# A change to a kernel

A Trainium2 kernel in Tile. Each change is traced through the code before it is run; then its result is given, and at the end why.

## The inputs

From the reference program:

~~~python
kernel_name = 'mk_conv_seq_d2_conv_nchw512_f4ee38'
~~~

The reference program's inputs, by name, type and shape:

~~~text
x: float32 [8, 512, 32, 32]
L0_conv_gn_weight: float32 [512]
L0_conv_gn_bias: float32 [512]
L0_conv_w_qkv: float32 [1536, 512]
L0_conv_b_qkv: float32 [1536]
L0_conv_w_proj: float32 [512, 512]
L0_conv_b_proj: float32 [512]
L1_conv_gamma: float32 [512]
L1_conv_beta: float32 [512]
L1_conv_q_w: float32 [512, 512]
L1_conv_q_b: float32 [512]
L1_conv_k_w: float32 [512, 512]
L1_conv_k_b: float32 [512]
L1_conv_v_w: float32 [512, 512]
L1_conv_v_b: float32 [512]
L1_conv_p_w: float32 [512, 512]
L1_conv_p_b: float32 [512]
~~~

## The kernel

This version passes the check below. Parts that the changes do not touch are left out, as marked.

~~~python
from contextlib import ExitStack
import concourse.bass as bass
import concourse.tile as tile
from concourse import mybir
from concourse.bass import ds, ts
from concourse.masks import make_identity
from concourse._compat import with_exitstack
F32 = mybir.dt.float32
I32 = mybir.dt.int32
AF = mybir.ActivationFunctionType
ALU = mybir.AluOpType
AX = mybir.AxisListType
P = 128
EPS = 1e-5
ORDER = (1, 5, 2, 6, 7, 3, 4)
NBIG = 32
RECIPROCALS_MIN, RECIPROCALS_MAX = 1e-20, 1e20
PARAMS = ["gn_w0", "gn_b0", "bq0", "bk0", "bv0", "bp0", "gn_w1", "gn_b1", "bq1", "bk1", "bv1", "bp1"]
@with_exitstack
def two_attention_blocks_kernel(
    ctx: ExitStack,
    tc: tile.TileContext,
# ... lines 23 to 27 left out
):
    nc = tc.nc
    B, C, T = x.shape
    KC = C // P
    HT = T // 2
    NS = T // P
    const = ctx.enter_context(tc.tile_pool(name="const", bufs=1))
    small = ctx.enter_context(tc.tile_pool(name="small", bufs=3))
    par = const.tile([P, 4 * len(PARAMS)], F32, name="par")
    nc.scalar.dma_start(par, params)
    gm = const.tile([P, 2, P], F32, name="gm")
    nc.scalar.dma_start(gm, gmat.rearrange("l p m -> p l m"))
    ident = const.tile([P, P], F32, name="ident")
    make_identity(nc, ident)
    ones = const.tile([P, P], F32, name="ones")
    nc.vector.memset(ones, 1.0)
    mhalf = const.tile([P, KC], F32, name="mhalf")
    nc.vector.memset(mhalf, -0.5)
    low_recs = const.tile([P, 2, P], F32, name="low_recs")
    nc.vector.memset(low_recs, 1.0)
    all_recs = const.tile([P, 2, P], F32, name="all_recs")
    nc.gpsimd.memset(all_recs, 0.0)
    def matmul(*args, **kw):
        tc.keep_in_program_order(nc.tensor.matmul(*args, **kw))
    def transpose(*args):
        tc.keep_in_program_order(nc.tensor.transpose(*args))
    def pcols(name):
        i = 4 * PARAMS.index(name)
        return par[:, i : i + 4]
    def pcol(name, c):
        return pcols(name)[:, c : c + 1]
    ubias = const.tile([P, KC], F32, name="ubias")
    obias = [const.tile([P, KC], F32, name=f"obias{i}") for i in range(2)]
    dram = ctx.enter_context(tc.tile_pool(name="dram", bufs=1, space=bass.MemoryType.DRAM))
    products = {n: dram.tile([C, C], F32, name=f"product_{n}") for n in "mz"}
    weights = {"q": w[0], "k": w[1], "v": w[2], "p": w[3], **products}
    class GroupNorm:
        def __init__(self, layer, uid, pinned=False):
            self.layer, self.uid, self.pinned = layer, uid, pinned
            self.mv = small.tile([P, KC, 2], F32, tag="mv", name=f"mv_{uid}")
            self.st = [None] * KC
        def half_stats(self, c, half, xh):
            if self.st[c] is None:
                self.st[c] = small.tile([P, 2, 6], F32, tag="bnst", bufs=8, name=f"bnst_{self.uid}_{c}")
            stats = nc.vector.bn_stats(self.st[c][:, half, :], xh)
            if self.pinned:
                tc.keep_in_program_order(stats)
        def end_stats(self, c):
            nc.vector.bn_aggr(self.mv[:, c, :], self.st[c])
        def stats(self, c, xt):
            for i in range(2):
                self.half_stats(c, i, xt[:, ts(i, HT)])
            self.end_stats(c)
        def group_mean(self, ps):
            mean, var = self.mv[:, :, 0], self.mv[:, :, 1]
            matmul(ps, gm[:, self.layer, :], mean, start=True, stop=True)
            self.gmean = small.tile([P, KC], F32, tag="gmean", name=f"gmean_{self.uid}")
            nc.vector.tensor_copy(self.gmean, ps)
            d = small.tile([P, KC], F32, tag="d", name=f"d_{self.uid}")
            nc.vector.tensor_sub(d, mean, self.gmean)
            d2 = small.tile([P, KC], F32, tag="d2", name=f"d2_{self.uid}")
            nc.vector.tensor_mul(d2, d, d)
            self.dv = small.tile([P, KC], F32, tag="dv", name=f"dv_{self.uid}")
            nc.vector.tensor_add(self.dv, d2, var)
        def affine(self, ps):
            matmul(ps, gm[:, self.layer, :], self.dv, start=True, stop=True)
            ve = small.tile([P, KC], F32, tag="ve", name=f"ve_{self.uid}")
            nc.vector.tensor_scalar(ve, ps, EPS, None, ALU.add)
            rstd = small.tile([P, KC], F32, tag="rstd", name=f"rstd_{self.uid}")
            nc.gpsimd.tensor_tensor(rstd, ve, mhalf, ALU.pow)
            self.s = small.tile([P, KC], F32, tag="s", bufs=4, name=f"s_{self.uid}")
            nc.gpsimd.tensor_tensor(self.s, rstd, pcols(f"gn_w{self.layer}"), ALU.mult)
            ms = small.tile([P, KC], F32, tag="ms", name=f"ms_{self.uid}")
            nc.gpsimd.tensor_tensor(ms, self.gmean, self.s, ALU.mult)
            self.b = small.tile([P, KC], F32, tag="b", bufs=4, name=f"b_{self.uid}")
            nc.gpsimd.tensor_tensor(self.b, pcols(f"gn_b{self.layer}"), ms, ALU.subtract)
        def apply(self, engine, dst, src, c):
            s, b = self.s[:, c : c + 1], self.b[:, c : c + 1]
            if engine is nc.scalar:
                tc.keep_in_program_order(nc.scalar.activation(dst, src, AF.Identity, bias=b, scale=s))
            else:
                engine.tensor_scalar(dst, src, s, b, ALU.mult, ALU.add)
    def left_sums(lo, hi, s124, add, sub):
        n = len(lo)
        s1, s2, s4 = ([f(j) for j in range(n)] for f in s124)
        a11, a21, a12, a22 = [l[0] for l in lo], [l[1] for l in lo], [h[0] for h in hi], [h[1] for h in hi]
        steps = [lambda j=j: add(s1[j], a21[j], a22[j]) for j in range(n)]
        steps += [lambda j=j: sub(s2[j], s1[j], a11[j]) for j in range(n)]
        steps += [lambda j=j: sub(a21[j], a11[j], a21[j]) for j in range(n)]
        steps += [lambda j=j: sub(s4[j], a12[j], s2[j]) for j in range(n)]
        return {1: a11, 2: a12, 3: s4, 4: a22, 5: s1, 6: s2, 7: a21}, steps
    def right_sums(lo, hi, t124, sub):
        n = len(lo)
        t1, t2, t4 = ([f(j) for j in range(n)] for f in t124)
        b11, b12, b21, b22 = [l[0] for l in lo], [l[1] for l in lo], [h[0] for h in hi], [h[1] for h in hi]
        steps = [lambda j=j: sub(t1[j], b12[j], b11[j]) for j in range(n)]
        steps += [lambda j=j: sub(t2[j], b22[j], t1[j]) for j in range(n)]
        steps += [lambda j=j: sub(b12[j], b22[j], b12[j]) for j in range(n)]
        steps += [lambda j=j: sub(t4[j], b21[j], t2[j]) for j in range(n)]
        return {1: b11, 2: b21, 3: b22, 4: t4, 5: t1, 6: t2, 7: b12}, steps
    def main_path(ctx):
        big = ctx.enter_context(tc.tile_pool(name="big", bufs=NBIG))
        wpool = ctx.enter_context(tc.tile_pool(name="wpool", bufs=3))
        upool = ctx.enter_context(tc.tile_pool(name="upool", bufs=1))
        rpool = ctx.enter_context(tc.tile_pool(name="rpool", bufs=2))
        rowpool = ctx.enter_context(tc.tile_pool(name="rows", bufs=3, space=bass.MemoryType.DRAM))
        spool = ctx.enter_context(tc.tile_pool(name="spill", bufs=2, space=bass.MemoryType.DRAM))
        ps_acc = ctx.enter_context(tc.tile_pool(name="ps_acc", bufs=2, space=bass.MemoryType.PSUM))
        def big_tile(name, shape=(P, T)):
            return big.tile(list(shape), F32, tag="big", name=name)
        def pair_tile(name):
            return big_tile(name, (P, 2, HT))
        def acc_tile(name):
            return ps_acc.tile([P, HT], F32, tag="acc", name=name)
        ps_pools = []
        ps_stack = ctx.enter_context(ExitStack())
        def psum_pools(stage, bufs):
            finish()
            ps_stack.close()
            ps_pools[:] = [
                ps_stack.enter_context(
                    tc.tile_pool(name=f"ps_{stage}_{n}", bufs=bufs, space=bass.MemoryType.PSUM)
                ) for n in "abc"
            ]
        def load_x(b, c, what):
            t = big_tile(f"{what}_{b}_{c}")
            nc.sync.dma_start(t, x[b, c * P : (c + 1) * P, :])
            return t
        background = []
        def run_background(n):
            for _ in range(min(n, len(background))):
                background.pop(0)()
        tail = []
        def finish():
            while tail:
                tail.pop(0)()
        def wino(uid, mm, done, middle=(6, 2, 5, 7), hooks=(), after=(), back=2):
# ... lines 165 to 167 left out
            def u_tile(what, i):
                return upool.tile([P, HT], F32, tag=f"{what}{i}", bufs=2 if what == "t" else 1, name=f"{what}{i}_{uid}")
            def upper(t, i, what):
                t[i] = u_tile(what, i)
                nc.vector.tensor_add(t[i], ps["b", i], t1[i])
            def step(p):
                n = bank[p]
                for i in range(2):
                    start = (n, i) not in ps
                    if start:
                        ps[n, i] = ps_pools["abc".index(n)].tile([P, HT], F32, tag="ps", name=f"ps{n}{i}_{uid}")
# ... lines 179 to 198 left out
            for p in middle:
                step(p)
            tail.extend([lambda: step(4), lambda: step(3), *after])
        wdram = {n: dram.tile([P, 7, 2, C // 2], F32, name=f"sums_{n}") for n in weights}
        def weight_factors(t):
            return {p: t[:, ORDER.index(p), :, :] for p in range(1, 8)}
        def prepare(n):
            t = wpool.tile([P, 7, 2, C // 2], F32, tag="w", name=f"prepare_{n}")
            half = lambda kh, mh: weights[n][ts(kh, C // 2), ts(mh, C // 2)].rearrange("(k p) m -> p k m", p=P)
            f = weight_factors(t)
            for p, kh, mh in ((1, 0, 0), (7, 0, 1), (4, 1, 1), (2, 1, 0)):
                nc.sync.dma_start(f[p], half(kh, mh))
            _, steps = left_sums(
                [(f[1], f[7])], [(f[2], f[4])], (lambda j: f[5], lambda j: f[6], lambda j: f[3]),
                lambda *a: tc.keep_in_program_order(nc.vector.tensor_add(*a)),
                lambda *a: tc.keep_in_program_order(nc.vector.tensor_sub(*a)),
            )
            return t, steps
        def keep(n, t):
            nc.sync.dma_start(wdram[n], t)
        wdram2 = {n: dram.tile([P, 7, 7, P], F32, name=f"sums2_{n}") for n in "qkm"}
        def keep2(n, t):
            u = wpool.tile([P, 4, 7, P], F32, tag="w", name=f"prepare2_{n}")
            quarter = lambda k, i: t[:, :, k, ts(i, P)]
            a11, a21, a12, a22 = quarter(0, 0), quarter(0, 1), quarter(1, 0), quarter(1, 1)
            s1, s2, s3, s4 = (u[:, i, :, :] for i in range(4))
            for dst, x, y, op in (
                (s1, a21, a22, ALU.add), (s2, s1, a11, ALU.subtract), (s3, a11, a21, ALU.subtract),
                (s4, a12, s2, ALU.subtract),
            ):
                tc.keep_in_program_order(nc.gpsimd.tensor_tensor(dst, x, y, op))
            for j, f in enumerate((a11, a12, s4, a22, s1, s2, s3)):
                nc.sync.dma_start(wdram2[n][:, :, j, :], f)
# ... lines 232 to 237 left out
        def load_weight():
            if uses:
                n = uses.pop(0)
                t = wpool.tile([P, 7 * C], F32, tag="w", name=f"w_{n[0]}_{len(uses)}")
                if isinstance(n, tuple):
                    t = t.rearrange("p (i j m) -> p i j m", i=4, j=7)
                    i = n[1]
                    t = t[:, : 4 - i]
                    nc.sync.dma_start(t, wdram2[n[0]][:, 4 * i : 4 + 3 * i])
                else:
                    t = t.rearrange("p (i k m) -> p i k m", i=7, k=2)
                    nc.sync.dma_start(t, wdram[n])
                loaded.append((n, t))
        def weight_part(n):
            name, t = loaded.pop(0)
            assert name == n
            return t
        def weight(n):
            return weight_factors(weight_part(n))
        def image_factors(h, uid, sub=nc.vector.tensor_sub):
            tiles = [pair_tile(f"t{i}_{uid}") for i in (1, 2, 4)]
            halves = lambda t: (t[:, :HT], t[:, HT:])
            return right_sums(
                [halves(t) for t in h[:2]], [halves(t) for t in h[2:]],
                [lambda j, t=t: t[:, j, :] for t in tiles], sub,
            )
        def by_channel(wf, hf, uid, done, **kw):
            def mm(p, i, ps, start):
                for k in range(2):
                    matmul(ps, wf[p][:, k, ts(i, P)], hf[p][k], start=start and k == 0, stop=k == 1, skip_group_check=True)
            wino(uid, mm, done, **kw)
        def by_token(wf, hf, name, **kw):
            out = [big_tile(f"{name}_{j}", (P, 2, C)) for j in range(NS // 2)]
            def mm(p, i, ps, start):
                for jj in range(2):
                    for k in range(2):
                        matmul(
                            ps[:, ts(jj, C // 2)], hf[p][k][:, ts(2 * i + jj, P)], wf[p][:, k, :],
                            start=start and (jj, k) == (0, 0), stop=(jj, k) == (1, 1), skip_group_check=True,
                        )
            def done(i, r, c, ps, u):
                dst = out[2 * c + i][:, :, ts(r, C // 2)]
                src = ps.rearrange("p (a b) -> p a b", a=2)
                if u is None:
                    nc.scalar.copy(dst, src)
                else:
                    nc.vector.tensor_add(dst, src, u.rearrange("p (a b) -> p a b", a=2))
            wino(name, mm, done, **kw)
            return out
        def biased(out, bias):
            def done(i, r, c, ps, u):
                oc = 2 * r + i
                dst = out[oc][:, ts(c, HT)]
                if u is None:
                    nc.scalar.activation(dst, ps, AF.Identity, bias=bias[:, oc : oc + 1])
                else:
                    nc.vector.scalar_tensor_tensor(dst, ps, bias[:, oc : oc + 1], u, ALU.add, ALU.add)
            return done
        def channel_tiles(name):
            return [big_tile(f"{name}_{c}") for c in range(KC)]
        def conv(wf, hf, bias, name, **kw):
            out = channel_tiles(name)
            by_channel(wf, hf, name, biased(out, bias), **kw)
            return out
        def inner_factors(hf, uid, pin=lambda ins: ins):
            f, steps = {}, []
            for p in ORDER:
                t = big_tile(f"inner{p}_{uid}", (P, 4, 2 * P))
                t1, t2, t3, t4 = (t[:, i, :] for i in range(4))
                b11, b12, b21, b22 = (hf[p][k][:, ts(i, 2 * P)] for k in range(2) for i in range(2))
                f[p] = {1: b11, 2: b21, 3: b22, 4: t4, 5: t1, 6: t2, 7: t3}
                def make(ops=((t1, b12, b11), (t2, b22, t1), (t3, b22, b12), (t4, b21, t2))):
                    for dst, x, y in ops:
                        pin(nc.gpsimd.tensor_tensor(dst, x, y, ALU.subtract))
                steps.append(make)
            return f, steps
        def conv2(n, f, bias, name, hooks=(), after=(), late=None):
            out = channel_tiles(name)
            hooks = list(hooks)
            def blocks(places, r, cc):
                if len(places) == 2 and places[0][0] == places[1][0] and places[0][1] < places[1][1]:
                    t = out[2 * places[0][0] + r].rearrange("p (c q n) -> p c q n", c=2, q=2)
                    return [t[:, :, cc, :]]
                return [
                    out[2 * i + r].rearrange("p (c q n) -> p c q n", c=2, q=2)[:, c : c + 1, cc, :] for i, c in places
                ]
            def add(dst, ps, x):
                n = max(len(dst), len(x))
                for i in range(n):
                    d = dst[i] if len(dst) == n else dst[0][:, i : i + 1, :]
                    nc.vector.tensor_add(d, ps[:, i : i + 1, :] if n > 1 else ps, x[i] if len(x) == n else x[0][:, i : i + 1, :])
            def more(dst, x, y, r, cc):
                (d,), (x,), (y,) = (blocks([at], r, cc) for at in (dst, x, y))
                nc.gpsimd.tensor_tensor(d, x, y, ALU.add)
            def biased_half(i, c):
                if bias is not None:
                    for r in range(2):
                        oc = 2 * i + r
                        t = out[oc][:, ts(c, HT)]
                        tc.keep_in_program_order(nc.scalar.activation(t, t, AF.Identity, bias=bias[:, oc : oc + 1]))
            def pair(s, products, y, x, final):
# ... lines 339 to 341 left out
                def bank(n):
                    ps[n] = ps_pools["abc".index(n)].tile([P, 2, 2 * P], F32, tag="ps", name=f"ps{n}_{name}_{s}")[:, :k, :]
                def keep_tmp(what, tag):
                    tmp[what] = upool.tile([P, 2, 2 * P], F32, tag=f"{tag}{s % 2}", name=f"{what}_{name}_{s}")[:, :k, :]
                    return tmp[what]
                def mm(n, j, start):
                    for i, p in enumerate(products):
                        matmul(
                            ps[n][:, i, :], w[:, i, j - 1, :], f[p][j], start=start and i == 0, stop=True, skip_group_check=True
                        )
                def step(j):
                    if j == 1:
                        bank("a")
                        mm("a", 1, True)
                        bank("b")
                        nc.scalar.copy(ps["b"], ps["a"])
                    elif j == 6:
# ... lines 359 to 361 left out
                        else:
                            add([keep_tmp("u2", "u")], ps["b"], blocks(x, 0, 1))
                            extra(0, 1, True, False)
                    elif j == 2:
                        mm("a", 2, False)
# ... lines 367 to 369 left out
                        else:
                            add(blocks(y, 0, 0), ps["a"], blocks(x, 0, 0))
                            extra(0, 0, True, True)
                    elif j == 5:
                        bank("c")
                        mm("c", 5, True)
                        if x is None:
                            nc.scalar.copy(keep_tmp("c5", "w"), ps["c"])
                        else:
                            add([keep_tmp("c5", "w")], ps["c"], blocks(x, 1, 1))
                            extra(1, 1, True, False)
                    elif j == 7:
                        mm("b", 7, False)
                        add(blocks(y, 1, 1), ps["b"], [tmp["c5"]])
                        extra(1, 1, False, True)
                    elif j == 3:
                        mm("c", 3, False)
                        add(blocks(y, 0, 1), ps["c"], [tmp["u2"]])
                        extra(0, 1, False, True)
                    elif j == 4:
                        mm("b", 4, False)
# ... lines 391 to 393 left out
                        else:
                            add(blocks(y, 1, 0), ps["b"], blocks(x, 1, 0))
                            extra(1, 0, True, True)
                    run_background(1)
                def extra(r, cc, read, written):
                    if products == (7,):
                        if read:
                            more((0, 1), (0, 1), (1, 1), r, cc)
                        if written:
                            more((1, 1), (1, 0), (1, 1), r, cc)
# ... lines 404 to 407 left out
                for g in hooks.pop(0) if hooks else ():
                    g()
                tail.extend([lambda: step(3), lambda: step(4)])
                tail.extend(final)
            weights2 = [weight_part((n, 0))]
            pair(0, (1, 5), [(1, 0), (1, 1)], None, [])
            pair(1, (2, 6), [(0, 0), (0, 1)], [(1, 0), (1, 0)], [load_weight, lambda: biased_half(0, 0)])
            weights2.append(weight_part((n, 1)))
            pair(2, (7,), [(1, 0)], [(0, 1)], [lambda: biased_half(1, 1)])
            last = [lambda: biased_half(1, 0), lambda: biased_half(0, 1)]
            if late is not None:
                late += last
                last = []
            pair(3, (3, 4), [(0, 1), (1, 0)], [(0, 1), (1, 0)], [load_weight, *last, *after])
            return out
        def reciprocals(total, uid, across, queue=nc.sync):
            sums = acc_tile(f"sums_{uid}")[:, : 2 * P].rearrange("p (a b) -> p a b", a=2)
            for i in range(4):
                matmul(sums[ts(i, 32), :, :], ones[:, :32], total[:, :, ts(i, P)], start=True, stop=True)
            rc = rpool.tile([P, 2, P], F32, tag="rc", name=f"rc_{uid}")
            nc.vector.reciprocal(rc, sums)
            nc.vector.tensor_tensor(low_recs, low_recs, rc, ALU.min)
            nc.gpsimd.tensor_tensor(all_recs, all_recs, rc, ALU.add)
            rows = rowpool.tile([2, 4, P], F32, tag="rows", name=f"rows_{uid}")
# ... lines 432 to 437 left out
            else:
                r = rpool.tile([P, HT], F32, tag="r", name=f"r_{uid}")
# ... lines 440 to 443 left out
        def attention0(b, q, k, v, a, extra):
            n = 0
            for hp in range(KC):
                for tb in (0, 1) if hp < KC - 1 else (1, 0):
# ... lines 448 to 450 left out
                    for s in range(NS):
                        sc = ps_pools[n % 3].tile([P, 2, HT], F32, tag="sc", name=f"sc_{uid}_{s}")
                        n += 1
                        for j in range(2):
                            matmul(
                                sc[:, j, :], k[hp][ts(j, 64), ts(s, P)], q[hp][ts(j, 64), ts(tb, HT)],
                                start=True, stop=True,
                            )
                        e = pair_tile(f"e_{uid}_{s}")
# ... lines 460 to 462 left out
                        elif s > 1:
                            nc.vector.tensor_add(total, total, e)
                        es.append(e)
                    for f in extra.pop(0) if extra else ():
                        f()
# ... lines 468 to 486 left out
        def scores1(b, gf, hf, uid, hooks):
# ... lines 488 to 493 left out
            def part(j):
                def mm(p, i, ps, start):
                    for k in range(2):
                        matmul(
                            ps, hf[p][k][:, ts(2 * j + i, P)], gf[p][k], start=start and k == 0, stop=k == 1, skip_group_check=True
                        )
                def done(i, r, c, ps, u):
# ... lines 501 to 507 left out
                    if (r, c) == (1, 0):
                        if s == 0:
                            background.append(lambda: nc.gpsimd.tensor_copy(flat, e[0]))
                        else:
                            background.append(lambda: nc.vector.tensor_add(flat, flat, e[s]))
                    elif (r, c) == (0, 1):
                        background.append(lambda: nc.vector.tensor_add(flat, flat, e[s]))
                        if i == 1:
                            t = [pair_tile(f"t{n}_{uid}_{j}") for n in (1, 2, 4)]
                            fs, steps = right_sums(
                                [halves(e[2 * j + n]) for n in range(2)], [halves(e[4 + 2 * j + n]) for n in range(2)],
                                [lambda n, t=t: t[:, n, :] for t in t], nc.vector.tensor_sub,
                            )
                            for p in fs:
                                ef[p] += fs[p]
                            background.extend(steps)
                wino(f"sc_{uid}_{j}", mm, done, middle=(6, 2, 5, 7) if j else (2, 5, 6, 7), hooks=hooks[j])
            for j in range(2):
                part(j)
            return e, total, ef
        def values1(b, zf, ef, r, xt, uid, hooks):
            def mm(p, i, ps, start):
                for k in range(4):
                    matmul(
                        ps, zf[p][k // 2][:, k % 2, ts(i, P)], ef[p][k], start=start and k == 0, stop=k == 3, skip_group_check=True
                    )
            def done(i, row, c, ps, u):
                oc = 2 * row + i
                o = upool.tile([P, HT], F32, tag="o", bufs=2, name=f"o_{uid}_{oc}_{c}")
                if u is None:
                    nc.vector.tensor_mul(o, ps, r[:, c, :])
                else:
                    nc.vector.tensor_add(o, ps, u)
                    nc.vector.tensor_mul(o, o, r[:, c, :])
                xh = xt[oc][:, ts(c, HT)]
                nc.vector.scalar_tensor_tensor(xh, o, obias[1][:, oc : oc + 1], xh, ALU.add, ALU.add)
                nc.sync.dma_start(out[b, oc * P : (oc + 1) * P, ts(c, HT)], xh)
            wino(f"av_{uid}", mm, done, middle=(2, 5, 6, 7), hooks=hooks, back=4)
        def raw(n, i):
            ts_ = [pair_tile(f"raw{n}_{h}") for h in range(2)]
            for kc in range(KC):
                nc.sync.dma_start(ts_[kc // 2][:, kc % 2, :], w[i, ts(kc, P), :])
            return [ts_[kc // 2][:, kc % 2, :] for kc in range(KC)]
        def ps_tile(n, name):
            return acc_tile(name) if n == "acc" else ps_pools["abc".index(n)].tile([P, HT], F32, tag="ps", name=name)
        def spread(f, n):
            for i in range(n):
                f(i, nc.scalar.copy if i % 2 else nc.vector.tensor_copy)
        def natural(wt, nm, banks):
            ts_ = [pair_tile(f"nat{nm}_{h}") for h in range(2)]
            t = [ts_[o // 2][:, o % 2, :] for o in range(KC)]
            pt = [ps_tile(banks[o // 2], f"tr_w{nm}_{o}") for o in range(KC)]
            for kc in range(KC):
                for o in range(KC):
                    transpose(pt[o][:, ts(kc, P)], wt[kc][:, ts(o, P)], ident)
            spread(lambda o, copy: tc.keep_in_program_order(copy(t[o], pt[o])), KC)
            return t
        def product(lhs, rhs, nm, hooks=()):
            hooks = dict(hooks)
            ts_ = [pair_tile(f"prod{nm}_{h}") for h in range(2)]
            for ic in range(KC):
                ps = ps_tile("a", f"ps_w{nm}_{ic}")
                for kc in range(KC):
                    matmul(ps, lhs[kc][:, ts(ic, P)], rhs[kc], start=(kc == 0), stop=(kc == KC - 1))
                    if ic * KC + kc in hooks:
                        hooks[ic * KC + kc]()
                nc.scalar.copy(ts_[ic // 2][:, ic % 2, :], ps)
                if ic % 2:
                    nc.sync.dma_start(
                        products[nm][ts(ic // 2, C // 2), :].rearrange("(kc p) o -> p kc o", p=P), ts_[ic // 2]
                    )
        def bias_products(lhs):
            n = len(lhs)
            ps = acc_tile("ps_bias")
            for kc in range(KC):
                for i, (m, vec) in enumerate(lhs):
                    matmul(ps[32 * i : 32 * i + 1, :], pcol(vec, kc), m[kc], start=(kc == 0), stop=(kc == KC - 1))
            row = big_tile("bias_rows")
            rows = dram.tile([n, C], F32, name="bias_rows_dram")
            for i in range(n):
                nc.vector.tensor_copy(row[32 * i : 32 * i + 1, :C], ps[32 * i : 32 * i + 1, :])
            nc.sync.dma_start(rows, row[0 : 32 * n : 32, :C])
            cols = const.tile([P, n, KC], F32, name="bias_cols")
            for i in range(n):
                nc.sync.dma_start(cols[:, i, :], rows[i].rearrange("(c p) -> p c", p=P))
            return [cols[:, i, :] for i in range(n)]
        def prologue():
            raw_k = raw("k", 5)
            raw_q = raw("q", 4)
            h0 = [load_x(0, c, "h0") for c in range(KC)]
            first = {n: prepare(n) for n in "vqk"}
            wk = natural(raw_k, "k", ("a", "b"))
            wq = natural(raw_q, "q", ("c", "acc"))
            norm = GroupNorm(0, "0_0", pinned=True)
            for c in range(KC):
                norm.stats(c, h0[c])
            hf, steps = image_factors(h0, "h0_0")
            def normed():
                norm.affine(acc_tile("gvar_0_0")[:, :KC])
                for c in range(KC):
                    norm.apply(nc.scalar if c % 2 else nc.gpsimd, h0[c], h0[c], c)
            product(
                wq, wk, "m", {6: lambda: norm.group_mean(acc_tile("gmean_0_0")[:, :KC]), 9: normed},
            )
            raw_v = raw("v", 6)
            raw_p = raw("p", 7)
            for f in first["v"][1]:
                f()
            background.extend(steps)
            for n in "qk":
                background.extend(first[n][1])
            v = by_token(weight_factors(first["v"][0]), hf, "v0_0", middle=(2, 5, 6, 7), back=4)
            finish()
            run_background(len(background))
            keep("v", first["v"][0])
            x1 = [load_x(1, c, "x1") for c in range(KC)] if B > 1 else []
            norm1 = GroupNorm(0, "0_1")
            background.extend(lambda c=c: norm1.stats(c, x1[c]) for c in range(len(x1)))
            q = conv(weight_factors(first["q"][0]), hf, pcols("bq0"), "q0_0")
            keep2("q", first["q"][0])
            k = conv(weight_factors(first["k"][0]), hf, pcols("bk0"), "k0_0")
            finish()
            keep2("k", first["k"][0])
            norm1.group_mean(acc_tile("gmean_0_1")[:, :KC])
            raw_p0 = raw("p0", 3)
            wv = natural(raw_v, "v", "bc")
            product(wv, raw_p, "z")
            norm1.affine(acc_tile("gvar_0_1")[:, :KC])
            bias = bias_products([(wk, "bq1"), (raw_p, "bv1"), (raw_p0, "bv0")])
            later = []
            for n in "pzm":
                t, steps = prepare(n)
                later.append(steps)
                later.append([lambda n=n, t=t: keep(n, t)])
            later[1].append(load_weight)
            later.append([
                lambda: tc.keep_in_program_order(nc.vector.tensor_copy(ubias, bias[0])),
                lambda: tc.keep_in_program_order(nc.vector.tensor_add(obias[1], bias[1], pcols("bp1"))),
                lambda: tc.keep_in_program_order(nc.vector.tensor_add(obias[0], bias[2], pcols("bp0"))),
            ])
            return v, q, k, norm1, later, lambda: (keep2("m", t), load_weight())
        psum_pools("first", 2)
        v, q, k, norm0, later, more_later = prologue()
        spills = {}
        def load_again(b, c, what):
            t = big_tile(f"{what}_{b}_{c}")
            nc.sync.dma_start(t, spills[b][c])
            return t
        def all_background():
            run_background(len(background))
        def begun(load, norm, b, what):
            t = [None] * KC
            def start(c):
                t[c] = load(b, c, what)
            return (
                t, [lambda c=c: start(c) for c in range(KC)],
                [lambda c=c: norm.apply(nc.scalar, t[c], t[c], c) for c in range(KC)],
            )
        def projection(b, af, xt, hooks=()):
            norm = GroupNorm(1, f"1_{b}", pinned=True)
            stats, rest = [], []
            def residual(i, r, c, ps, u):
                oc = 2 * r + i
                xh = xt[oc][:, ts(c, HT)]
                tc.keep_in_program_order(
                    nc.vector.scalar_tensor_tensor(xh, ps, obias[0][:, oc : oc + 1], xh, ALU.add, ALU.add)
                )
                if (r, c) == (1, 1):
                    rest.append(lambda: tc.keep_in_program_order(nc.vector.tensor_add(xh, xh, u)))
                elif u is not None:
                    nc.vector.tensor_add(xh, xh, u)
                stats.append(lambda: norm.half_stats(oc, c, xh))
                if c == 1 - r:
                    stats.append(lambda: norm.end_stats(oc))
            def add_rest():
                for f in rest:
                    f()
            def store():
                spills[b] = spool.tile([KC, P, T], F32, tag="spill", name=f"spill_{b}")
                for c in range(KC):
                    nc.sync.dma_start(spills[b][c], xt[c])
            by_channel(
                weight("p"), af, f"p_{b}", residual, middle=(5, 6, 7, 2), hooks=[[], [], hooks, [], [add_rest]],
                after=[load_weight, store],
            )
            return norm, stats
        def norm_hooks(norm, uid):
            return [
                [], [all_background], [lambda: norm.group_mean(acc_tile(f"gmean_{uid}")[:, :KC])],
                [lambda: norm.affine(acc_tile(f"gvar_{uid}")[:, :KC])],
            ]
        def values(b, hf, hooks=()):
            inner, steps = inner_factors(hf, f"h0_{b}")
            background.extend(steps)
            norm = None
            if b + 1 < B:
                norm = GroupNorm(0, f"0_{b + 1}")
                for c in range(KC):
                    background.append(lambda c=c: norm.stats(c, load_x(b + 1, c, "ahead")))
            v = by_token(weight("v"), hf, f"v0_{b}", middle=(2, 5, 6, 7), hooks=hooks, back=4, after=[load_weight])
            return v, inner, norm
        def keys_and_queries(b, f, norm, hooks):
            k = conv2("k", f, None, f"k0_{b}", hooks)
            hooks = [[all_background], [], []]
            if norm:
                hooks[1].append(lambda: norm.group_mean(acc_tile(f"gmean_0_{b + 1}")[:, :KC]))
                hooks[2].append(lambda: norm.affine(acc_tile(f"gvar_0_{b + 1}")[:, :KC]))
            late = []
            q = conv2("q", f, pcols("bq0"), f"q0_{b}", hooks, late=late)
            return q, k, late
        def layer1_scores(b, hf, inner):
            after = [lambda: background.extend(gsteps)]
            if inner:
                g = conv2("m", inner, ubias, f"g1_{b}", after=after)
            else:
                g = conv(weight("m"), hf, ubias, f"g1_{b}", middle=(2, 5, 6, 7), back=4, after=[load_weight, *after])
            stiles = [pair_tile(f"sg{i}_{b}") for i in (1, 2, 4)]
            halves = lambda t: (t[:, :HT], t[:, HT:])
            gf, gsteps = left_sums(
                [halves(t) for t in g[:2]], [halves(t) for t in g[2:]],
                [lambda j, t=t: t[:, j, :] for t in stiles], nc.vector.tensor_add, nc.vector.tensor_sub,
            )
            return gf
        def layer1_rest(b, hf, gf, hooks, ahead):
            finish()
            e, total, ef = scores1(b, gf, hf, f"1_{b}", hooks)
            state = {}
            def sums():
                state["r"] = reciprocals(total, f"1_{b}", True)
            z = by_token(
                weight("z"), hf, f"z1_{b}", hooks=[[], [], [], [], [sums]], back=3,
                after=[load_weight, lambda: background.extend(zsteps)],
            )
            all_background()
            xt = [load_again(b, c, "x") for c in range(KC)]
            stiles = [big_tile(f"sz{i}_{b}", (P, 2, 2, C // 2)) for i in (1, 2, 4)]
            halves = lambda t: (t[:, :, : C // 2], t[:, :, C // 2 :])
            zf, zsteps = left_sums(
                [halves(t) for t in z[:2]], [halves(t) for t in z[2:]],
                [lambda j, t=t: t[:, j, :, :] for t in stiles], nc.vector.tensor_add, nc.vector.tensor_sub,
            )
            values1(b, zf, ef, state["r"], xt, f"1_{b}", ahead)
        for b in range(B):
            extra = [[] for _ in range(2 * 2 * KC)]
            for i, fs in enumerate(later):
                extra[i] += fs
            later = []
            h, loads, applies = [], [], []
            if b > 0:
                h, loads, applies = begun(load_again, norm1, b - 1, "h1")
            elif B > 1:
                h, loads, applies = begun(load_x, norm0, 1, "h0")
            for f in loads:
                f()
            for i, f in enumerate(applies):
                extra[2 * i + 1].append(f)
            a = channel_tiles(f"a0_{b}")
            af, steps = image_factors(a, f"a_{b}", lambda *t: tc.keep_in_program_order(nc.vector.tensor_sub(*t)))
            if b > 0:
                hf, t = image_factors(h, f"h1_{b - 1}")
                extra[0] += late
                for i, fs in enumerate((t[:1], t[1:2], (t[2], t[4]), (t[6], t[3]), (t[5], t[7]), steps[:2], steps[2:4])):
                    extra[2 * i + 3] += fs
            elif B > 1:
                hf, t = image_factors(h, "h0_1")
                for i, fs in enumerate((t[:2], (t[2], t[4]), (t[6], t[3]), (t[5], t[7]))):
                    extra[2 * i + 7] += fs
            psum_pools(f"attention_{b}", 1)
            scaled = attention0(b, q, k, v, a, extra)
            if b > 0:
                for f in steps[4:7]:
                    f()
            psum_pools(f"products_{b}", 2)
            xt = [load_x(b, c, "x") for c in range(KC)]
            if b > 0:
                inner, sums2 = inner_factors(hf, f"h1_{b - 1}", tc.keep_in_program_order)
                for f in sums2:
                    f()
                norm1, stats = projection(b, af, xt, [scaled, steps[7]])
                gf = layer1_scores(b - 1, hf, inner)
                if b + 1 < B:
                    h, loads, applies = begun(load_x, norm0, b + 1, "h0")
                else:
                    h, loads, applies = begun(load_again, norm1, b, "h1")
                ahead = [loads, *([f] for f in applies)]
                hooks = [[], [], [lambda: background.extend(stats)]], norm_hooks(norm1, f"1_{b}")
                layer1_rest(b - 1, hf, gf, hooks, ahead)
                if b + 1 < B:
                    hf, steps = image_factors(h, f"h0_{b + 1}")
                    background.extend(steps)
                    v, f, norm0 = values(b + 1, hf)
                    q, k, late = keys_and_queries(b + 1, f, norm0, ())
            elif B > 1:
                more_later()
                v, f, norm0 = values(1, hf, [[], steps[:4], steps[4:7], [scaled, steps[7]]])
                norm1, stats = projection(0, af, xt)
                load_weight()
                hooks = norm_hooks(norm1, "1_0")
                hooks[0].append(lambda: background.extend(stats))
                q, k, late = keys_and_queries(1, f, norm0, hooks)
            else:
                for f in (*steps[:7], scaled, steps[7]):
                    f()
                all_background()
                norm1, stats = projection(0, af, xt)
                finish()
                background.extend(stats)
                for f in sum(norm_hooks(norm1, "1_0"), []):
                    f()
                h, loads, applies = begun(load_again, norm1, 0, "h1")
                for f in loads + applies:
                    f()
        hf, steps = image_factors(h, f"h1_{B - 1}")
        background.extend(steps)
        gf = layer1_scores(B - 1, hf, None)
        layer1_rest(B - 1, hf, gf, ((), ()), ())
        finish()
        good = small.tile([P, 2], F32, tag="good", name="good")
        for i, (t, op, limit, within) in enumerate(
            ((low_recs, ALU.min, RECIPROCALS_MIN, ALU.is_ge), (all_recs, ALU.add, RECIPROCALS_MAX, ALU.is_le))
        ):
            extreme = small.tile([P, 1], F32, tag="extreme", name=f"extreme{i}")
            nc.vector.tensor_reduce(extreme, t, AX.XY, op)
            nc.vector.tensor_scalar(good[:, i : i + 1], extreme, limit, None, within)
        both = small.tile([P, 1], F32, tag="both", name="both")
        nc.vector.tensor_mul(both, good[:, 0:1], good[:, 1:2])
        ps = acc_tile("ps_good")
        matmul(ps[0:1, 0:1], both, ones[:, 0:1], start=True, stop=True)
        nc.vector.tensor_scalar(flag, ps[0:1, 0:1], -1.0, float(P), ALU.mult, ALU.add)
    def general_path(b, ctx):
        imgs = ctx.enter_context(tc.tile_pool(name="gimg", bufs=1))
        qkpool = ctx.enter_context(tc.tile_pool(name="gqka", bufs=1))
        work = ctx.enter_context(tc.tile_pool(name="gwork", bufs=2))
        ps_sc = ctx.enter_context(tc.tile_pool(name="gps_sc", bufs=2, space=bass.MemoryType.PSUM))
        ps_acc = ctx.enter_context(tc.tile_pool(name="gps_acc", bufs=2, space=bass.MemoryType.PSUM))
        wpool = ctx.enter_context(tc.tile_pool(name="gw", bufs=2))
        def weight(n):
            t = wpool.tile([P, KC, C], F32, tag="w", name=f"g_w_{n}")
            nc.sync.dma_start(t, weights[n].rearrange("(kc p) o -> p kc o", p=P))
            return t
        def acc_tile(name):
            return ps_acc.tile([P, HT], F32, tag="acc", name=name)
        def normed(layer, xt):
            norm = GroupNorm(layer, f"general_{layer}")
            for c in range(KC):
                norm.stats(c, xt[c])
            norm.group_mean(acc_tile(f"g_gmean_{layer}")[:, :KC])
            norm.affine(acc_tile(f"g_gvar_{layer}")[:, :KC])
            h = [imgs.tile([P, T], F32, tag=f"h{c}", name=f"g_h{layer}_{c}") for c in range(KC)]
            for c in range(KC):
                norm.apply(nc.vector, h[c], xt[c], c)
            return h
        def by_channel(wt, h, biases, name):
            t = [qkpool.tile([P, T], F32, tag=f"{name}{oc}", name=f"g_{name}_{oc}") for oc in range(KC)]
            for oc in range(KC):
                for th in range(2):
                    ps = acc_tile(f"g_ps_{name}_{oc}_{th}")
                    for kc in range(KC):
                        nc.tensor.matmul(
                            ps, wt[:, kc, ts(oc, P)], h[kc][:, ts(th, HT)], start=(kc == 0), stop=(kc == KC - 1)
                        )
                    nc.vector.tensor_scalar(t[oc][:, ts(th, HT)], ps, biases[:, oc : oc + 1], None, ALU.add)
            return t
        def by_token(wt, h, name):
            t = qkpool.tile([P, NS, C], F32, tag="v", name=f"g_{name}")
            for s in range(NS):
                ps = acc_tile(f"g_ps_{name}_{s}")
                for kc in range(KC):
                    nc.tensor.matmul(ps, h[kc][:, ts(s, P)], wt[:, kc, :], start=(kc == 0), stop=(kc == KC - 1))
                nc.vector.tensor_copy(t[:, s, :], ps)
            return t
        def softmax_transposed(score, scale, uid):
            sc = ps_sc.tile([P, T], F32, tag="sc", name=f"g_sc_{uid}")
            for sh in range(2):
                score(sc[:, ts(sh, HT)], sh)
            top = work.tile([P, 1], F32, tag="top", name=f"g_top_{uid}")
            nc.vector.tensor_reduce(top, sc, AX.X, ALU.max)
            ntop = work.tile([P, 1], F32, tag="ntop", name=f"g_ntop_{uid}")
            nc.vector.tensor_scalar(ntop, top, -scale, None, ALU.mult)
            e = work.tile([P, T], F32, tag="e", name=f"g_e_{uid}")
            rsum = work.tile([P, 1], F32, tag="rsum", name=f"g_rsum_{uid}")
            nc.scalar.activation(e, sc, AF.Exp, bias=ntop, scale=scale, accum_out=rsum)
            rinv = work.tile([P, 1], F32, tag="rinv", name=f"g_rinv_{uid}")
            nc.vector.reciprocal(rinv, rsum)
            nc.vector.tensor_scalar(e, e, rinv, None, ALU.mult)
            eT = work.tile([P, NS, P], F32, tag="eT", name=f"g_eT_{uid}")
            for g in range(NS // 4):
                pt = acc_tile(f"g_tr_{uid}_{g}")
                for j in range(4):
                    nc.tensor.transpose(pt[:, ts(j, P)], e[:, ts(4 * g + j, P)], ident)
                nc.vector.tensor_copy(eT[:, ts(g, 4), :], pt.rearrange("p (a b) -> p a b", a=4))
            return eT
        xt = [imgs.tile([P, T], F32, tag=f"x{c}", name=f"g_x_{c}") for c in range(KC)]
        for c in range(KC):
            nc.sync.dma_start(xt[c], x[ds(b, 1), c * P : (c + 1) * P, :].rearrange("b p t -> (b p) t"))
        h = normed(0, xt)
        q = by_channel(weight("q"), h, pcols("bq0"), "q")
        k = by_channel(weight("k"), h, pcols("bk0"), "k")
        v = by_token(weight("v"), h, "v0")
        a = [qkpool.tile([P, T], F32, tag=f"a{c}", name=f"g_a_{c}") for c in range(KC)]
        for hp in range(KC):
            for t in range(NS):
                ps = acc_tile(f"g_av0_{hp}_{t}")
                for j in range(2):
                    rows = slice(j * 64, (j + 1) * 64)
                    def score(dst, sh, rows=rows):
                        nc.tensor.matmul(dst, q[hp][rows, ts(t, P)], k[hp][rows, ts(sh, HT)], start=True, stop=True)
                    eT = softmax_transposed(score, (C // 8) ** -0.5, f"0_{hp}_{t}_{j}")
                    for s in range(NS):
# ... lines 917 to 935 left out
            def score(dst, sh):
                for kc in range(KC):
                    nc.tensor.matmul(
                        dst, g[kc][:, ts(t, P)], h[kc][:, ts(sh, HT)], start=(kc == 0), stop=(kc == KC - 1)
                    )
# ... lines 941 to 951 left out
    flag = const.tile([1, 1], I32, name="flag")
# ... lines 953 to 958 left out
def kernel(**inputs):
# ... lines 960 to 963 left out
    B, C, H, W = x.shape
    NH, KC = 8, C // P
# ... lines 966 to 986 left out
    args = [nc.dram_tensor(n, a.shape, mybir.dt.from_np(a.dtype), kind="ExternalInput").ap() for n, a in arrays.items()]
    args.append(nc.dram_tensor("out", (B, C, H * W), F32, kind="ExternalOutput").ap())
# ... lines 989 to 993 left out
~~~

## The check

Each version is built for the chip and then run in the instruction-level simulator with its race detector on. The run must end, and the outputs must be finite and agree with the reference within bounds. A version can fail by a data race, a semaphore race, a deadlock, NaN or inf, wrong values, a read of memory that it has not written, or a refusal by the build. The simulator fills memory that was never written with NaN and refuses most reads of bytes that still belong to an earlier tile. Tile gives a tile its slot at its first write; tiles of one tag take their slots in the order in which the code first writes them, while other ready work may be reordered; a deadlock over slots is found when the kernel is built.

## Change 1, to the kernel above

~~~diff
--- before.py
+++ after.py
@@ -625,9 +625,11 @@
             background.extend(lambda c=c: norm1.stats(c, x1[c]) for c in range(len(x1)))
             q = conv(weight_factors(first["q"][0]), hf, pcols("bq0"), "q0_0")
             keep2("q", first["q"][0])
-            k = conv(weight_factors(first["k"][0]), hf, pcols("bk0"), "k0_0")
+            t, steps = prepare("m")
+            k = conv(weight_factors(first["k"][0]), hf, pcols("bk0"), "k0_0", hooks=[[], [], [], [], steps])
             finish()
             keep2("k", first["k"][0])
+            keep2("m", t)
             norm1.group_mean(acc_tile("gmean_0_1")[:, :KC])
             raw_p0 = raw("p0", 3)
             wv = natural(raw_v, "v", "bc")
@@ -635,19 +637,19 @@
             norm1.affine(acc_tile("gvar_0_1")[:, :KC])
             bias = bias_products([(wk, "bq1"), (raw_p, "bv1"), (raw_p0, "bv0")])
             later = []
-            for n in "pzm":
+            for n in "pz":
                 t, steps = prepare(n)
                 later.append(steps)
-                later.append([lambda n=n, t=t: keep(n, t)])
-            later[1].append(load_weight)
+                later.append([lambda n=n, t=t: keep(n, t), load_weight])
             later.append([
                 lambda: tc.keep_in_program_order(nc.vector.tensor_copy(ubias, bias[0])),
                 lambda: tc.keep_in_program_order(nc.vector.tensor_add(obias[1], bias[1], pcols("bp1"))),
                 lambda: tc.keep_in_program_order(nc.vector.tensor_add(obias[0], bias[2], pcols("bp0"))),
+                load_weight,
             ])
-            return v, q, k, norm1, later, lambda: (keep2("m", t), load_weight())
+            return v, q, k, norm1, later
         psum_pools("first", 2)
-        v, q, k, norm0, later, more_later = prologue()
+        v, q, k, norm0, later = prologue()
         spills = {}
         def load_again(b, c, what):
             t = big_tile(f"{what}_{b}_{c}")
@@ -664,7 +666,7 @@
                 [lambda c=c: norm.apply(nc.scalar, t[c], t[c], c) for c in range(KC)],
             )
         def projection(b, af, xt, hooks=()):
-            norm = GroupNorm(1, f"1_{b}", pinned=True)
+            norm = GroupNorm(1, f"1_{b}", pinned=b > 0)
             stats, rest = [], []
             def residual(i, r, c, ps, u):
                 oc = 2 * r + i
@@ -790,7 +792,7 @@
                 else:
                     h, loads, applies = begun(load_again, norm1, b, "h1")
                 ahead = [loads, *([f] for f in applies)]
-                hooks = [[], [], [lambda: background.extend(stats)]], norm_hooks(norm1, f"1_{b}")
+                hooks = [[], [], [lambda: background.extend(stats)]], [[], *norm_hooks(norm1, f"1_{b}")]
                 layer1_rest(b - 1, hf, gf, hooks, ahead)
                 if b + 1 < B:
                     hf, steps = image_factors(h, f"h0_{b + 1}")
@@ -798,10 +800,8 @@
                     v, f, norm0 = values(b + 1, hf)
                     q, k, late = keys_and_queries(b + 1, f, norm0, ())
             elif B > 1:
-                more_later()
                 v, f, norm0 = values(1, hf, [[], steps[:4], steps[4:7], [scaled, steps[7]]])
                 norm1, stats = projection(0, af, xt)
-                load_weight()
                 hooks = norm_hooks(norm1, "1_0")
                 hooks[0].append(lambda: background.extend(stats))
                 q, k, late = keys_and_queries(1, f, norm0, hooks)
~~~

### Trace

**Step 1. The diff, hunk by hunk.**
- Prologue, first part: `prepare("m")` moves before conv "k". Its four sums become hook group 4 of that conv, and `keep2("m", t)` follows `keep2("k", ...)`. This touches tag "w" (3 slots), `products["m"]` and `wdram2["m"]`.
- Prologue, second part: the loop runs over "pz" instead of "pzm". `load_weight` is attached after each `keep` and after the bias group. The returned `more_later` lambda is gone.
- Call site: five values are unpacked.
- `projection`: `pinned=b > 0`, so the statistics of batch 0 are no longer held in program order.
- Batch loop, b > 0: an empty group is put before `norm_hooks` for part 1 of the scores.
- Batch loop, b == 0: `more_later()` and the explicit `load_weight()` are removed.

**Step 2. Slots of tag "w" in the prologue.** First writes come in this order: v, q, k, u_q, m, u_k, u_m, p, z. Call the slots A, B and C.
- v, q and k take A, B and C. `keep("v", ...)` is the last reader of v, so u_q takes A.
- m takes B once q has ended, or A once u_q has ended, whichever is free first. The last readers of q are conv "q" and `keep2("q", ...)`.
- Conv "q" leaves `step(4)` and `step(3)` in `tail`, traced only after `prepare("m")`. Can m overwrite weights that those steps still read? The release of a tile depends on all its accessors, so if m takes B, its four DMAs wait for the last matmul of q.
- Can that wait close a cycle? The q steps need `hf` and the PSUM tiles of conv q, and neither comes from m. Sync DMAs behind m, such as those of `keep2("k", ...)`, come later and are not needed by those steps. No cycle appears.

**Step 3. u_k and u_m.** u_k needs a slot while k (C) and m are alive. The other slot comes free when q has ended or when the DMAs of `keep2("q", ...)` have read u_q. u_m then takes that slot or C after u_k or k ends, and it only needs m in its own. p and z take slots as they come free. The readers of m (its four sums and `keep2`) are all traced by then and need nothing from p or z, so there is no slot deadlock.

**Step 4. Are the sums of m complete before `keep2`?** With n = 1, `left_sums` returns four steps. They write f[5], f[6], f[7] and f[3] in place. `keep2` reads all seven factors through `t[:, :, k, ts(i, P)]`. Group index 4 is also used by `projection` (`[add_rest]`) and by the z product (`[sums]`), so five groups are consumed by five steps: step 1 and the four of `middle`. The body of `wino` is partly left out, and that is as far as the printed lines go. `keep2` is traced after the conv, so dependency tracking orders it after the sums. The source `products["m"]` was written by `product(wq, wk, "m", ...)` before. `f[7]` holds a11 − a21 after the in-place step, just as for q and k.

**Step 5. Count of `load_weight` calls.**
- Old, to the end of `projection(0)`: one in `later[1]`, one in `more_later`, one after v, one after p, and one explicit. That is five.
- New: three in `later`, one after v, one after p. That is also five.

The order of `uses` is unaltered (its lines are left out). With p and z kept before the second load, three loaded weights fill three slots. The fourth load waits for the v weights, and it is queued as `after=[load_weight]` behind their last step. The count agrees.

**Step 6. Who writes `wdram["m"]`?** `keep(n, t)` is the only printed writer: `nc.sync.dma_start(wdram[n], t)`. In the old code its calls were `keep("v", ...)` and the loop over "pzm", so m was stored as the sixth group. In the new code the calls are `keep("v", ...)` and the loop over "pz". m gets only `keep2("m", t)`, which writes `wdram2["m"]`, a different DRAM tile.

Is `wdram["m"]` still read? After the batch loop, `layer1_scores(B - 1, hf, None)` runs. `inner` is None, so the branch is `g = conv(weight("m"), hf, ubias, ...)`. `weight("m")` pops `loaded` and asserts `name == n`, so the entry must be the string "m". In `load_weight` a string is not a tuple, so the DMA is `nc.sync.dma_start(t, wdram[n])` with n = "m". Every batch count B reaches this line, and conv2 with `wdram2["m"]` serves only the earlier batches.

The left-out lines 232 to 237 stand where `uses` and `loaded` are set up. The diff alters nothing there, and no printed line fills `wdram["m"]`. The [128, 7, 2, 256] tile is therefore read without ever being written.

**Step 7. Same question for the others.** q and k have no `keep` in either version. Their later uses are `weight_part((n, 0))` and `(n, 1)`, tuples that go to `wdram2`. p, z and v are kept. Only m needs both forms, since it has both a two-level and a one-level reader.

**Step 8. Norm hooks.** Part 1 now gets five groups: [], [], [all_background], [group_mean], [affine]. The last is index 4, which is reached. The statistics enter `background` in group 2 of part 0, and `all_background` drains them before `group_mean`. The order holds.

**Step 9. Unpinned statistics for batch 0.** `bn_stats` reads `xh` after its adds by tracked dependencies, and `bn_aggr` reads `st`. Only scheduling freedom changes. The "bnst" tag has 8 slots for 4 tiles per norm, and no value depends on the pin.

**Step 10. Weighing.** The slot moves, load counts and hooks close. What remains is the DMA that loads the one-level m weights for the last batch from a DRAM tile with no writer, on every schedule. The fill would be NaN, but the read of unwritten memory itself is met first, before the scores matmul can spread it. The forecast is a failure by a read of memory that was never written.

Verdict before the run: it reads memory that it has not written, or goes out of bounds (chance of passing: 4 in 100).

### Result

The version produced NaN or inf.

~~~text
NonfiniteError: sums_m_109 has 458752 nan elements, 100%
~~~

## Trying a fix

Step 6 of the trace found this fault. The 458752 elements of `sums_m_109` are 128 · 7 · 2 · 256, the whole of `wdram["m"]`, so 100% NaN means that nothing wrote the tile. The repair has to supply `keep("m", t)` after the sums and before `t` is released.

~~~diff
--- before.py
+++ after.py
@@ -630,4 +630,5 @@
             finish()
             keep2("k", first["k"][0])
+            keep("m", t)
             keep2("m", t)
             norm1.group_mean(acc_tile("gmean_0_1")[:, :KC])
~~~

`keep` writes all seven factors to `wdram["m"]` after the four sums, and `keep2` only reads `t`, so both forms are filled before their loads. The new DMA adds one reader to the slot of `t` but no tile, and it waits for nothing that needs a later slot. The number of `load_weight` calls stays. The remaining risk is a second fault in the moved hooks or the unpinned statistics, hidden so far by the NaN; it looks small. Chance of passing: 88 in 100.

The patched version passed the check.

The pass confirms that `wdram["m"]` now gets its data, and that slots and hooks hold in the simulator; the patched version was not run on a chip. The patch cures the fault and gives up no part of the change. It costs one more reader that the slot of `t` waits for before `p` or `z` can take it. No run tested the other hunks alone, and the printed code shows no other place to mend.

## Why change 1 failed

The rule comes from the description of the check: memory that was never written holds NaN. A load from a DRAM tile such as `wdram["m"]` brings in only what some earlier DMA stored there, and a store of `wdram2["m"]` does nothing for `wdram["m"]`. Before the change, the third trip of `for n in "pzm":` put into `later` the call of `keep` that made that store.

By the code, a chip would fetch whatever DRAM held, and the last image's layer-1 scores would rest on it. Whether `flag` would then send the work to `general_path` is not shown.

The trace in hindsight. Step 6 decided the case, and steps 7 and 10 hold on the cause. Step 10 and the verdict name the wrong kind of failure, a read of memory that was never written: the run reported a NonfiniteError. That the fault is met at this tile, before a matmul can spread it, agrees with the message, which names the DRAM tile itself.

Recounted and holding: five `load_weight` calls on both sides in step 5, nine first writes of tag "w" in step 2, five hook groups in step 8. The hook consumption in steps 4 and 8 rested on left-out lines of `wino`, and the load order in step 5 on the unseen `uses`. The pass of the patched version settles, for the simulator only, the doubts over slots, load count, hooks and the unpinned statistics taken together.

To carry over. When a change replaces or moves the preparation of a buffer that exists in two stored forms, list the readers of each form, including the last-iteration branch, and check that each form still has its own writer.
